# A change to a kernel

A Trainium2 kernel in raw Bass. Each change is traced through the code before it is run; then its result is given, and at the end why.

## The inputs

From the reference program:

~~~python
kernel_name = 'mk_early_fusion_d1_tok_img256_r4_ef3f9c'
~~~

The reference program's inputs, by name, type and shape:

~~~text
x: float32 [64, 64, 64, 1]
txt: float32 [64, 32, 64]
L0_tok_p_w: float32 [32, 3]
L0_tok_p_b: float32 [32]
L0_tok_fw: float32 [4, 2, 32, 32, 12, 12, 2]
L0_tok_w1_w: float32 [4, 32, 32]
L0_tok_w1_b: float32 [4, 32]
L0_tok_w2_w: float32 [4, 32, 32]
L0_tok_w2_b: float32 [4, 32]
L0_tok_q1_w: float32 [4, 32]
L0_tok_q1_b: float32 [4]
L0_tok_q2_w: float32 [1, 4]
L0_tok_q2_b: float32 [1]
L0_ffn_Wg: float32 [64, 8]
L0_ffn_bg: float32 [8]
L0_ffn_bias: float32 [8]
L0_ffn_W1: float32 [8, 64, 128]
L0_ffn_b1: float32 [8, 128]
L0_ffn_W2: float32 [8, 128, 64]
L0_ffn_b2: float32 [8, 64]
~~~

## The kernel

This version passes the check below. Parts that the changes do not touch are left out, as marked.

~~~python
from contextlib import ExitStack
import numpy as np
import concourse.bass as bass
from concourse import mybir
ALU = mybir.AluOpType
ACT = mybir.ActivationFunctionType
AX = mybir.AxisListType
F32 = mybir.dt.float32
F16 = mybir.dt.float16
P = 128
B = 64
S = 64
C = 32
L = 4
MODES = 12
KX = 2 * MODES
MID = 4
OCT = 8
NOCT = C // OCT
N = OCT * B
XP = 16
CH = MODES * B
HC = CH // 2
TXT = 32
SEQ = S + TXT
D = 64
NT = 48
E = 8
HID = 128
T_DB, T_EA, T_D1, T_D2, T_ID, T_BM, T_M32, T_GX, T_GY, T_SEL, T_END = np.cumsum(
    [0, P, 2 * P, 64, 64, P, 16, 32, 32, 1, E * P]).tolist()
def constant_table():
    t = np.zeros((P, T_END), np.float64)
    y = np.arange(S)
    ky = np.arange(MODES)
# ... lines 36 to 39 left out
    for x2 in range(2):
# ... lines 41 to 53 left out
    for x2 in range(2):
# ... lines 55 to 72 left out
def paced(eng, first, lo, hi, last, step):
    for k in range(first, lo):
        step(k, k % 2, k // 2)
    with eng.Fori(lo // 2, hi // 2) as i:
        for p in range(2):
            step(i * 2 + p, p, i)
    for k in range(hi, last):
        step(k, k % 2, k // 2)
def paced4(eng, lo, hi, last, step):
    for k in range(lo):
        step(k, k % 4, k // 2)
    with eng.Fori(lo // 4, hi // 4) as i:
        for q in range(4):
            step(i * 4 + q, q, i * 2 + q // 2)
    for k in range(hi, last):
        step(k, k % 4, k // 2)
def wait_alone(eng, sem, value, passed):
    eng.wait_ge(sem, value)
    if not isinstance(value, int):
        eng.sem_inc(passed, 1)
def inside(k, lo, hi):
    return not isinstance(k, int) or lo <= k < hi
def operator_stage(nc, A, scratch, tokens_out):
    with ExitStack() as ctx:
        def sb(name, shape, dt=F32):
            return ctx.enter_context(nc.sbuf_tensor(name, shape, dt))
        def sem(name):
            return ctx.enter_context(nc.semaphore(name))
        tab = sb("tab", [P, T_SEL])
        spec = sb("spec", [P, MODES, CH])
        field = sb("field", [P, XP * N])
        half = sb("half", [P, XP, N])
# ... lines 105 to 111 stand in the diff
        w1all = sb("w1all", [P, L, P])
        w2all = sb("w2all", [P, L, P])
        w1s = sb("w1s", [P, P])
        w2s = sb("w2s", [P, P])
# ... lines 116 to 125 left out
        q2b = sb("q2b", [32, 1])
        qb = sb("qb", [P, 2])
        dbh = sb("dbh", [P, 2, P], F16)
# ... lines 129 to 140 stand in the diff
        ps_a = [ps[:, 6, :], ps[:, 7, :]]
        ps_w2, ps_mix, ps_w1 = (ps[:, 2 * i:2 * i + 2, 0:HC] for i in range(3))
        def ea(g):
            return tab[:, T_EA + P * g:T_EA + P * (g + 1)]
        def by_octet(ap):
            return ap.rearrange("p (c o b) -> p o c b", c=16, o=OCT)
        def octets_of(ap):
            return ap.rearrange("p (o c b) -> p o c b", c=16, o=OCT)
        d1, d2 = tab[:, T_D1:T_D1 + 64], tab[:, T_D2:T_D2 + 64]
        ident, bmask = tab[:, T_ID:T_ID + P], tab[:, T_BM:T_BM + 16]
        scale, unscale = scl[:, 4:5], scl[:, 5:6]
# ... lines 152 to 170 stand in the diff
        q_act, q2_mm, h_ev, h_st = (sem(n) for n in ("q_act", "q2_mm", "h_ev", "h_st"))
        NCONST = 9 + 4 * 3
        z_d, u_d, t_d, r_d = (scratch[n] for n in ("z", "u", "t", "r"))
# ... lines 174 to 189 left out
        def register(*values):
            return not all(isinstance(v, int) for v in values)
        @block.sync
        def _(sp):
            prime(sp, *u_st)
            def const(dst, src):
                sp.dma_start(dst, src).then_inc(const_ld, 16)
            const(tab[:, :], A["table"][:, 0:T_SEL])
            sp.dma_start(xs, A["xt"]).then_inc(x_ld, 16)
# ... lines 199 to 205 left out
            sp.wait_ge(zeroed, 1)
            const(wg[:, 0, 0:OCT], A["pc"])
            for i in range(4):
                const(w1all[32 * i:32 * i + 32, :, 32 * i:32 * i + 32], A["w1t"].rearrange("l i o -> i l o"))
                const(w2all[32 * i:32 * i + 32, 1:L, 32 * i:32 * i + 32],
                      A["w2t"].rearrange("l i o -> i l o")[:, 0:L - 1, :])
                const(w2all[32 * i:32 * i + MID, 0, 32 * i:32 * i + 32], A["pt"])
            def store_half(m, hb, n):
# ... lines 214 to 245 stand in the diff
                        for s in range(2):
# ... lines 247 to 260 stand in the diff
                    if forward:
                        store_half(m + 1, 0, n)
# ... lines 263 to 292 stand in the diff
            g_ = nc.gpsimd
            g_.memset(w1all[:, :, :], 0.0)
            g_.memset(w2all[:, :, :], 0.0)
            g_.memset(wg[:, 0, :], 0.0).then_inc(zeroed, 1)
            g_.memset(b2all[:, :, :], 0.0)
# ... lines 298 to 360 stand in the diff
            if j % 2 == on:
                eng.wait_ge(x_mm, m * 6 + j + 1)
                if register(m) or m > 0 or j >= 2:
                    eng.wait_ge(r_st[on], m * 96 + 32 * (j // 2))
                copy = nc.scalar.copy if on == 0 else nc.vector.tensor_copy
                copy(rr[:, on, :], ps_a[on]).then_inc(x_ev[on], 1)
# ... lines 367 to 380 stand in the diff
                    if inside(k, 0, XP):
                        if register(m, k) or k >= 2:
                            act.wait_ge(rt_ok[0], m * XP + k - 1)
                            act.wait_ge(rt_ok[1], m * XP + k - 1)
                            if forward:
                                act.wait_ge(y_mm, m * XP + k - 1)
# ... lines 387 to 396 stand in the diff
                                                     scale=unscale).then_inc(r_ok[g], 1)
                    if forward and inside(k, 1, XP + 1):
                        act.wait_ge(y_mm, m * XP + k)
                        if isinstance(k, int) and k in (1, 3) and (register(m) or m > 0):
                            act.wait_ge(t_st[k // 2], m * 64)
                        nc.scalar.copy(octets_of(half[:, k - 1, :]), by_octet(ps_f)).then_inc(y_ev, 1)
# ... lines 403 to 408 left out
            act.wait_ge(x_ld, 16)
            act.wait_ge(zeroed, 3)
            main(0, None, True, False, False)
# ... lines 412 to 423 stand in the diff
                        act.wait_ge(mix_mm, l * MODES + c)
# ... lines 425 to 435 stand in the diff
                    for j in range(6):
                        forward_x_evac(0, l * NOCT + NOCT, j)
            def epilogue():
                act.wait_ge(qb_ok, 1)
                act.wait_ge(q_ad, (1 + L * NOCT) * XP)
                def step(k, p, i):
                    nc.scalar.activation(qacc[:, k, :], qacc[:, k, :], ACT.Relu, bias=qb[:, 0:1]).then_inc(q_act, 1)
# ... lines 443 to 445 left out
        def _(dve):
            prime(dve, a_lo)
            v = nc.vector
            for p in range(2):
                for g in range(2):
                    rc = by_octet(r[:, p, g, :])
# ... lines 452 to 460 left out
            for p in range(2):
                for g in range(2):
                    rc = by_octet(r[:, p, g, :])
# ... lines 464 to 466 left out
            v.tensor_scalar(dbh[:, 0, :], tab[:, T_DB:T_DB + P], 1024.0, None, ALU.mult).then_inc(b_ok, 1)
# ... lines 468 to 474 left out
            v.tensor_copy(q1rep.rearrange("p (a o b) -> p a o b", a=4, b=4),
                          q1t[:, None, :, None].broadcast_to([C, 4, MID, 4])).then_inc(b_ok, 1)
            for i in range(1 + L * NOCT):
                dve.wait_ge(g_mm, i + 1)
                gp = ps_b[0][i % 2][:, 0:MID]
                v.tensor_tensor(gall[:, i, :, :, :], gp[:, None, :, None].broadcast_to([P, 4, MID, 4]),
                                bmask.rearrange("p (a b) -> p a b", a=4)[:, :, None, :].broadcast_to([P, 4, MID, 4]),
                                ALU.mult).then_inc(g_ok, 1)
            v.tensor_scalar(q2m[:, :], tab[:, T_M32:T_M32 + 32], q2c[:, 0:1], None, ALU.mult).then_inc(b_ok, 1)
            dve.wait_ge(qb_mm, 1)
# ... lines 485 to 494 stand in the diff
                    v.tensor_copy(gs[:, :], gall[:, 0, :, :, :].rearrange("p a o b -> p (a o b)")).then_inc(gs_ok, 1)
                else:
                    dve.wait_ge(q_mm, m * XP)
                    v.tensor_copy(gs[:, :], gall[:, bass.ds(m, 1), :, :, :].rearrange("p m a o b -> p (m a o b)")
                                  ).then_inc(gs_ok, 1)
                def step(k, q, i):
                    p = q % 2
                    if inside(k, 1, XP + 1):
                        for g in range(2):
                            dve.wait_ge(r_ok[g], m * XP + k)
                            if g == 0 and (register(m, k) or k >= 3):
                                dve.wait_ge(q_mm, m * XP + k - 2)
                            v.transpose(rt[:, 1 - p, g, :], r[:, 1 - p, g, :]).then_inc(rt_ok[g], 1)
                    if inside(k, 2, XP + 2):
                        dve.wait_ge(q_mm, m * XP + k - 1)
                        if ob is None:
                            v.tensor_copy(qacc[:, k - 2, :], ps_q).then_inc(q_ad, 1)
                        else:
                            v.tensor_tensor(qacc[:, k - 2, :], ps_q, qacc[:, k - 2, :], ALU.add).then_inc(q_ad, 1)
                    if more and inside(k, 1, MODES + 1):
                        low_half(ob + 1, k - 1, (q - 1) % 4)
                    if after and isinstance(k, int) and k >= MODES:
                        forward_x_evac(1, m - 1, k - MODES)
# ... lines 518 to 521 left out
            def scale_of_layer(l):
# ... lines 523 to 530 left out
                v.tensor_reduce(scl[0:1, 1:2], ps_a[0][0:1, 0:P], AX.X, ALU.max).then_inc(one_ok, 1)
# ... lines 532 to 539 left out
            def spectral(l, first):
                if not first:
# ... lines 542 to 548 stand in the diff
                            dve.wait_ge(mix_mm, l * MODES + c - 1)
                            dve.wait_ge(f_cp, l * MODES + c - 1)
                        v.tensor_tensor(fst[:, p, :].rearrange("p (a n) -> p a n", a=2), ps_w2,
                                        spec[:, c, :].rearrange("p (a n) -> p a n", a=2), ALU.add).then_inc(f_new, 1)
                        dve.wait_ge(f_new, (l * MODES + c) * 2 + 1)
                        v.tensor_scalar(fst[:, p, 0:B], fst[:, p, 0:B],
                                        b2all[:, bass.ds(l, 1), bass.ds(c, 1)].rearrange("p l c -> p (l c)"),
# ... lines 556 to 573 stand in the diff
                    for j in range(6):
                        forward_x_evac(1, l * NOCT + NOCT, j)
# ... lines 576 to 582 stand in the diff
        def _(pe):
            prime(pe, a_mm, b_mm)
            mm = nc.tensor.matmul
            pe.wait_ge(const_ld, 16 * NCONST)
            pe.wait_ge(b_ok, 7)
            for i in range(1 + L * NOCT):
                if i >= 2:
                    pe.wait_ge(g_ok, i - 1)
                mm(ps_b[0][i % 2][:, 0:MID], wrep[:, P * i:P * i + P], q1t[:, :], start=True, stop=True).then_inc(g_mm, 1)
# ... lines 592 to 596 left out
            def stage_a(m, ky, p, i):
                pe.wait_ge(a_lo, (m * MODES + ky - 1 if not isinstance(ky, int) or ky >= 2 else m * MODES) + 1)
                rhs = zt[:, ky // 2, :] if isinstance(ky, int) else zt[:, bass.ds(i, 1), :].rearrange("p i n -> p (i n)")
                mm(ps_a[p], ea(p), rhs, start=True, stop=True).then_inc(a_mm, 1)
# ... lines 601 to 624 stand in the diff
                    if forward and inside(k, 1, XP + 1):
                        if register(m, k) or k >= 2:
                            pe.wait_ge(y_ev, m * XP + k - 1)
                        for g in range(2):
                            pe.wait_ge(r_ok[g], m * XP + k)
# ... lines 630 to 640 left out
                    if more and inside(k, 0, MODES):
                        if isinstance(k, int) and k == 0:
                            start_a(ob + 1, gdone_last if not forward else m if first else m - 1)
                        stage_a(ob + 1, k, p, i)
                    if after and isinstance(k, int) and k >= MODES:
                        forward_x(m - 1, k - MODES, ob + 2 if more else ob + 1)
# ... lines 647 to 653 stand in the diff
            for j in range(6):
                forward_x(0, j, 0)
            def spectral(l, first):
                pe.wait_ge(wts, l * 2 + 2)
                m = l * NOCT + 1
                for g in range(2):
# ... lines 660 to 672 stand in the diff
                        pe.wait_ge(f_new, (l * MODES + c) * 2)
# ... lines 674 to 685 stand in the diff
                        pe.wait_ge(zc_ev, l * MODES + c - 1)
                        if register(l, c) or c >= 3:
                            pe.wait_ge(zo_ev, l * MODES + c - 2)
# ... lines 689 to 695 stand in the diff
                mm(ps_a[1][:, 0:1], ones[:, :], scl[0:1, 1:2], start=True, stop=True).then_inc(all_mm, 1)
            def octets(l, forward):
                pe.wait_ge(f_new, l * (2 * MODES) + 2 * MODES)
                pe.wait_ge(zc_ev, l * MODES + MODES)
                pe.wait_ge(zo_ev, l * MODES + MODES)
# ... lines 701 to 709 left out
            def epilogue():
                def step(k, p, i):
                    if not isinstance(k, int) or k >= 2:
                        pe.wait_ge(h_ev, k - 1)
                    pe.wait_ge(q_act, k + 1)
                    mm(ps_a[p][0:32, :], q2m[:, :], qacc[:, k, :], start=True, stop=True).then_inc(q2_mm, 1)
                paced(pe, 0, 2, XP, XP, step)
            layers(pe, octets, spectral, epilogue)
def token_stage(nc, A, h_d, out):
    with ExitStack() as ctx:
        def sb(name, shape, dt=F32):
            return ctx.enter_context(nc.sbuf_tensor(name, shape, dt))
        def sem(name):
            return ctx.enter_context(nc.semaphore(name))
        NG = NT // 4
        NC = NT // 8
        SCALE = 256.0
# ... lines 727 to 734 left out
        zt = fhl[:, 0, :, :, :].rearrange("p t c d -> p (t c d)").bitcast(F32)
# ... lines 736 to 738 left out
        rs = sb("rsum", [P, NT, NC])
# ... lines 740 to 755 left out
        hb = e[:, :, :].rearrange("p a (b n) -> p a b n", b=2)
        hw = sb("hw", [P, 2, 2, 512])
        ps = ctx.enter_context(nc.psum_tensor("ps_tok", [P, 8, 512], F32))
        ld, small, chain, rooted = sem("ld"), sem("small"), sem("chain"), sem("rooted")
        sp_passed = sem("sp_passed_tok")
        to_root, root_ok = sem("to_root"), sem("root_ok")
        idh_ok, split_ok = sem("idh_ok"), sem("split_ok")
        p_mm, p_ev = sem("p_mm"), [sem("p_ev0"), sem("p_ev1")]
        s_mm, exp_ok, fj_ok, pv_mm = (sem(n) for n in ("s_mm", "exp_ok", "fj_ok", "pv_mm"))
        ot_ok, ot_mm, att_ok = (sem(n) for n in ("ot_ok", "ot_mm", "att_ok"))
        z_ok, zt_mm, zt_ok, lg_mm, cw_ok, wt_mm, wt_ok = (sem(n) for n in (
# ... lines 767 to 784 stand in the diff
            for dst, src in (
                    (self32[:, :], A["table"][:, T_SEL:T_END]),
                    (w1[0:64, 0, :, :], A["ew1"].rearrange("e c h -> c e h")),
# ... lines 788 to 792 left out
                sp.dma_start(dst, src).then_inc(small, 16)
            ov = out.rearrange("b (r t) d -> (b r) (t d)", r=2)
            with sp.Fori(0, NC) as q:
                wait_alone(sp, o_ok, q + 1 + 1, sp_passed)
                sp.dma_start(ov[:, bass.ds(q * 8 * D, 8 * D)], tok[:, bass.ds(q * 8, 8), :].rearrange("p t d -> p (t d)")
                             ).then_inc(o_st, 16)
            sp.wait_ge(o_st, 16 * NC)
# ... lines 800 to 810 left out
        def _(dve):
# ... lines 812 to 847 left out
            with dve.Fori(0, NC) as ci:
                def step(j, p, i):
                    if not (isinstance(j, int) and j < 2):
                        dve.wait_ge(pv_mm, ci * NT + j - 1)
                    else:
                        dve.wait_ge(att_ok, ci + 1)
                    v.tensor_copy(fj[:, p, :], f[:, bass.ds(j, 1), :].rearrange("p t d -> p (t d)")
                                  ).then_inc(fj_ok, 1)
# ... lines 856 to 909 left out
            for i in range(NG):
                dve.wait_ge(wt_mm, i + 1)
                cols = slice(512 * i, 512 * i + 512)
                src = ps[0:E, 3 + i % 2, :]
# ... lines 914 to 932 left out
        def _(act):
# ... lines 934 to 941 left out
            with act.Fori(0, NC) as ci:
                def step(j, p, i):
                    act.wait_ge(s_mm, ci * NT + j + 1)
                    if not (isinstance(j, int) and j < 2):
                        act.wait_ge(pv_mm, ci * NT + j - 1)
                    else:
                        act.wait_ge(ot_ok, ci + 1)
                    nc.scalar.activation(e[:, p, :], ps[:, 2 * p:2 * p + 2, :].rearrange("p a n -> p (a n)"), ACT.Exp,
                                         scale=1.0 / (SCALE * SCALE),
                                         accum_out=rs[:, bass.ds(j, 1), bass.ds(ci, 1)].rearrange("p t c -> p (t c)")
                                         ).then_inc(exp_ok, 1)
# ... lines 953 to 969 left out
        def _(pe):
            mm = nc.tensor.matmul
            pe.wait_ge(idh_ok, 1)
            pe.wait_ge(split_ok, 1)
            with pe.Fori(0, NG // 2) as i:
                for p in range(2):
                    pe.wait_ge(p_ev[p], i + 1)
                    for kind in range(3):
                        for t in range(4):
                            src = fhl[:, kind, bass.ds(i * 8 + (4 * p + t), 1), :, :].rearrange("p t c d -> p (t c d)")
# ... lines 980 to 983 left out
            with pe.Fori(0, NC) as ci:
                def step(j, p, i):
                    if inside(j, 0, NT):
                        if not (isinstance(j, int) and j < 2):
                            pe.wait_ge(exp_ok, ci * NT + j - 1 + 1)
                        else:
                            pe.wait_ge(exp_ok, ci * NT + 1)
                        for h in range(2):
                            for kind in range(2):
                                last = mm(ps[:, 2 * p + h, :], x[:, 1 + kind, bass.ds(j * P, P)],
                                          x[:, 0, bass.ds(ci * 1024 + 512 * h, 512)], start=(kind == 0), stop=(kind == 1))
                        last.then_inc(s_mm, 1)
                    if inside(j, 1, NT + 1):
                        pe.wait_ge(exp_ok, ci * NT + j + 1)
                        pe.wait_ge(fj_ok, ci * NT + j)
                        if isinstance(j, int) and j == 1:
                            pe.wait_ge(ot_ok, ci + 1)
                        q = 1 - p
                        for h in range(2):
                            last = mm(ps[64 * h:64 * h + 64, 4, :], fj[:, q, :], e[:, q, 512 * h:512 * h + 512],
                                      start=isinstance(j, int) and j == 1, stop=isinstance(j, int) and j == NT)
                        last.then_inc(pv_mm, 1)
# ... lines 1006 to 1012 left out
            for i in range(NC):
                if i >= 2:
                    pe.wait_ge(zt_ok, i - 1)
                for s in range(4):
                    t = 8 * i + 2 * s
                    src = z[:, t:t + 2, :].rearrange("p t d -> p (t d)")
# ... lines 1019 to 1034 left out
            with pe.Fori(0, NC) as q:
# ... lines 1036 to 1065 left out
                pe.wait_ge(o_ok, q + 1)
                for s in range(4):
                    last = nc.tensor.transpose(ps[:, 7, P * s:P * s + P], ot[:, P * s:P * s + P], idt[:, :])
# ... lines 1069 to 1080 stand in the diff
    import concourse.bacc as _bacc
    from concourse.bass_utils import run_bass_kernel_spmd as _run
    def get(name):
# ... lines 1084 to 1115 left out
    A = {name[3:]: nc.dram_tensor(name, a.shape, mybir.dt.from_np(a.dtype), kind="ExternalInput").ap()
# ... lines 1117 to 1121 left out
~~~

## The check

Each version is built for the chip and then run in the instruction-level simulator with its race detector on. The run must end, and the outputs must be finite and agree with the reference within bounds. A version can fail by a data race, a semaphore race, a deadlock, NaN or inf, wrong values, a read of memory that it has not written, or a refusal by the build. The simulator fills memory that was never written with NaN and refuses most reads of bytes that still belong to an earlier tile.

## Change 1, to the kernel above

~~~diff
--- before.py
+++ after.py
@@ -105,7 +105,7 @@
         qacc = sb("qacc", [P, XP, N])
         zt = sb("zt", [P, MODES // 2, N])
         u = sb("u", [P, 2, 2, 2, N], F16)
-        tt = sb("tt", [P, 2, 2, N])
+        tt = sb("tt", [P, 3, 2, N])
         rr = sb("rr", [P, 2, N])
         r = sb("r", [P, 2, 2, N])
         rt = sb("rt", [P, 2, 2, N])
@@ -129,12 +129,17 @@
         peak = sb("peak", [P, MODES + 1])
         scl = sb("scl", [P, 8])
         ones = sb("ones", [1, P])
-        wch, rs, fst, zc, zo = (field[:, 2 * CH * i:2 * CH * (i + 1)].rearrange("p (s n) -> p s n", s=2)
-                                for i in range(5))
-        f16 = field[:, :].bitcast(F16).rearrange("p (g k n) -> p g k n", g=2, k=XP)
+        fst, zc = (field[:, 2 * CH * i:2 * CH * (i + 1)].rearrange("p (s n) -> p s n", s=2) for i in range(2))
+        zo = field[:, 4 * CH:8 * CH].rearrange("p (s n) -> p s n", s=4)
+        wch, rs = (half[:, :, :].rearrange("p k n -> p (k n)")[:, 4 * CH * i:4 * CH * (i + 1)].rearrange(
+            "p (s n) -> p s n", s=4) for i in range(2))
+        f16 = field[:, :].bitcast(F16).rearrange("p (k g n) -> p k g n", g=2, k=XP)
+        u_first = [u[:, 0, :, :, :], u[:, 1, :, :, :]] + [
+            b[:, p, :, :].rearrange("p g n -> p (g n)").bitcast(F16).rearrange("p (h y n) -> p h y n", h=2, y=2)
+            for b in (r, rt) for p in range(2)]
         wrep = half[0:C, 0:5, :].rearrange("p k n -> p (k n)")[:, 0:(1 + L * NOCT) * P]
         q1rep = half[0:C, 5, 0:64]
-        xs = tt[:, :, :, :].rearrange("p s y n -> p (s y n)").rearrange("p (x b) -> p x b", b=B)
+        xs = tt[:, 0:2, :, :].rearrange("p s y n -> p (s y n)").rearrange("p (x b) -> p x b", b=B)
         ps = ctx.enter_context(nc.psum_tensor("ps", [P, 8, 512], F32))
         ps_b = [[ps[:, 2 * p + g, :] for g in range(2)] for p in range(2)]
         ps_q, ps_f = ps[:, 4, :], ps[:, 5, :]
@@ -152,19 +157,19 @@
         const_ld, zeroed, x_ld = sem("const_ld"), sem("zeroed"), sem("x_ld")
         sp_passed, pool_passed, pe_passed = sem("sp_passed"), sem("pool_passed"), sem("pe_passed")
         g_mm, g_ok, b_ok, qb_mm, qb_ok = (sem(n) for n in ("g_mm", "g_ok", "b_ok", "qb_mm", "qb_ok"))
-        w_ld, rs_ld = [sem("w_ld0"), sem("w_ld1")], [sem("rs_ld0"), sem("rs_ld1")]
+        w_ld, rs_ld = ([sem(f"{n}{i}") for i in range(4)] for n in ("w_ld", "rs_ld"))
         w_neg, w2_mm, f_new, f_cp = (sem(n) for n in ("w_neg", "w2_mm", "f_new", "f_cp"))
         mix_mm, zc_ev, w1_mm, zo_ev, wts = (sem(n) for n in ("mix_mm", "zc_ev", "w1_mm", "zo_ev", "wts"))
         zo_peak = sem("zo_peak")
         peak_ok, row_mm, one_ok, all_mm, scale_ok = (sem(n) for n in (
             "peak_ok", "row_mm", "one_ok", "all_mm", "scale_ok"))
-        z_st = [sem("z_st0"), sem("z_st1")]
+        z_st = [sem(f"z_st{i}") for i in range(4)]
         zt_ld, a_mm, a_hi, a_lo = (sem(n) for n in ("zt_ld", "a_mm", "a_hi", "a_lo"))
         u_st, ut_ld, b_mm = [sem("u_st0"), sem("u_st1")], [sem("ut_ld0"), sem("ut_ld1")], sem("b_mm")
         r_ok, rt_ok = ([sem(f"{n}{g}") for g in range(2)] for n in ("r_ok", "rt_ok"))
         q_mm, q_ad, y_mm, y_ev = (sem(n) for n in ("q_mm", "q_ad", "y_mm", "y_ev"))
         t_st = [sem("t_st0"), sem("t_st1")]
-        tt_ld = [sem("tt_ld0"), sem("tt_ld1")]
+        tt_ld = [sem(f"tt_ld{i}") for i in range(3)]
         x_mm, x_ev = sem("x_mm"), [sem("x_ev0"), sem("x_ev1")]
         r_st = [sem("r_st0"), sem("r_st1")]
         gs_ok = sem("gs_ok")
@@ -214,32 +219,52 @@
                 wait_alone(sp, y_ev, m * XP + 8 * (hb + 1), sp_passed)
                 for g in range(2):
                     for x2 in range(2):
-                        row, x0 = 64 * g + 24 * x2, 32 * g + 16 * hb + x2
-                        dst = t_d[bass.ds(n * S + x0, 8, 2), :, :, :].rearrange("k r y n -> (r y) k n")
+                        row, x0 = 64 * g + 24 * x2, 32 * hb + 2 * g + x2
+                        dst = t_d[bass.ds(n * S + x0, 8, 4), :, :, :].rearrange("k r y n -> (r y) k n")
                         sp.dma_start(dst, half[row:row + 24, 8 * hb:8 * hb + 8, :]).then_inc(t_st[hb], 16)
+            def tt_load(m, n, j):
+                if j == 0:
+                    for hb in range(2):
+                        wait_alone(sp, t_st[hb], m * 64 + 64, sp_passed)
+                if register(m) or m > 0 or j >= 3:
+                    wait_alone(sp, x_mm, m * 6 + j - 2, sp_passed)
+                for ri in range(2):
+                    sp.dma_start(tt[64 * ri:64 * ri + 64, j % 3, :, :],
+                                 t_d[bass.ds(n * S, S), ri, 2 * j:2 * j + 2, :]).then_inc(tt_ld[j % 3], 16)
             store_half(0, 0, 0)
             store_half(0, 1, 0)
+            sp.wait_ge(r_ok[0], XP)
+            sp.wait_ge(r_ok[1], XP)
+            for j in range(6):
+                tt_load(0, 0, j)
             def spectral(l, first):
-                if not first:
-                    wait_alone(sp, b_mm, l * (2 * XP * NOCT) + 1, sp_passed)
-                def load(c, p, i):
-                    if register(l, c) or c >= 2:
-                        wait_alone(sp, mix_mm, l * MODES + c - 1, sp_passed)
-                    sp.dma_start(wch[:, p, :], A["fwt"][l, :, c, :]).then_inc(w_ld[p], 16)
-                    if isinstance(c, int) and c == 0:
-                        for s in range(2):
-                            wait_alone(sp, r_st[s], 96 if first else l * (96 * NOCT) + 96, sp_passed)
+                def w_load(c, q):
+                    sp.dma_start(wch[:, q, :], A["fwt"][l, :, c, :]).then_inc(w_ld[q], 16)
+                def rs_load(c, q):
                     for h in range(2):
                         for ri in range(2):
                             row, n = 64 * h + 32 * ri, (OCT if first else C)
                             src = r_d[0:n, KX * ri + MODES * h + c, :]
-                            sp.dma_start(rs[row:row + n, p, :], src).then_inc(rs_ld[p], 16)
-                paced(sp, 0, 2, MODES, MODES, load)
+                            sp.dma_start(rs[row:row + n, q, :], src).then_inc(rs_ld[q], 16)
+                def load(c, q, i):
+                    if isinstance(c, int) and c < 4:
+                        rs_load(c, q)
+                    else:
+                        wait_alone(sp, w2_mm, l * MODES + c - 3, sp_passed)
+                        rs_load(c, q)
+                        wait_alone(sp, mix_mm, l * MODES + c - 3, sp_passed)
+                        w_load(c, q)
+                for c in range(4):
+                    w_load(c, c)
+                for s in range(2):
+                    wait_alone(sp, r_st[s], 96 if first else l * (96 * NOCT) + 96, sp_passed)
+                paced4(sp, 4, 12, MODES, load)
             def octets(l, forward):
-                def u_store(n, bt):
+                def u_store(n, bt, src=None):
                     m = l * NOCT + n
                     wait_alone(sp, a_lo, m * MODES + 2 * bt + 2 + 1, sp_passed)
-                    sp.dma_start(u_d[bass.ds(n * P, P), :, 2 * bt:2 * bt + 2, :], u[:, bt % 2, :, :, :]).then_inc(u_st[bt % 2], 16)
+                    sp.dma_start(u_d[bass.ds(n * P, P), :, 2 * bt:2 * bt + 2, :],
+                                 u[:, bt % 2, :, :, :] if src is None else src).then_inc(u_st[bt % 2], 16)
                 def field_load(n, b, first):
                     m = l * NOCT + n
                     if b == 0:
@@ -247,14 +272,18 @@
                             wait_alone(sp, u_st[s], m * 48 + 48 + 1, sp_passed)
                     if not first:
                         wait_alone(sp, b_mm, m * (2 * XP) + (16 * b - 16 + 1), sp_passed)
-                    for g in range(2):
-                        for x2 in range(2):
-                            for ri in range(2):
-                                row, x0 = 48 * x2 + 24 * ri, n * P + S * ri + 32 * g + 16 * b + x2
-                                src = u_d[bass.ds(x0, 8, 2), :, :, :].rearrange("k s y n -> (s y) k n")
-                                sp.dma_start(f16[row:row + 24, g, 8 * b:8 * b + 8, :], src).then_inc(ut_ld[b], 16)
+                    for x2 in range(2):
+                        for ri in range(2):
+                            row, x0 = 48 * x2 + 24 * ri, n * P + S * ri + 32 * b + x2
+                            src = u_d[bass.ds(x0, 16, 2), :, :, :].rearrange("x s y n -> (s y) x n")
+                            dst = f16[row:row + 24, 8 * b:8 * b + 8, :, :].rearrange("p k g n -> p (k g) n")
+                            sp.dma_start(dst, src).then_inc(ut_ld[b], 16)
                 def main(n, more, after):
                     m = l * NOCT + n
+                    back = after and forward
+                    if back:
+                        for j in range(3):
+                            tt_load(m, n - 1, j)
                     if more:
                         for bt in range(3):
                             u_store(n + 1, bt)
@@ -263,30 +292,35 @@
                     if more:
                         for bt in range(3, 6):
                             u_store(n + 1, bt)
+                    if back:
+                        tt_load(m, n - 1, 3)
+                    if more:
                         field_load(n + 1, 0, False)
+                    if back:
+                        tt_load(m, n - 1, 4)
+                        tt_load(m, n - 1, 5)
+                    if more:
                         field_load(n + 1, 1, False)
                     if forward:
                         store_half(m + 1, 1, n)
                 for bt in range(6):
-                    u_store(0, bt)
+                    u_store(0, bt, u_first[bt])
                 wait_alone(sp, f_cp, l * MODES + MODES, sp_passed)
-                for s in range(2):
-                    wait_alone(sp, z_st[s], l * (64 * 6) + 64 * 6, sp_passed)
+                for s in range(4):
+                    wait_alone(sp, z_st[s], l * 192 + 192, sp_passed)
                 for b in range(2):
                     field_load(0, b, True)
                 in_layer(sp, main)
+                if forward:
+                    for j in range(6):
+                        tt_load(l * NOCT + NOCT, NOCT - 1, j)
             def epilogue():
                 sp.wait_ge(h_ev, XP)
-                hd = tokens_out.rearrange("(c b) (g k x) (a y) -> g x a b k c y", b=4, g=2, k=XP, a=2)
-                for g in range(2):
-                    for x2 in range(2):
-                        for a in range(2):
-                            row = 16 * g + 8 * x2 + 4 * a
-                            for b in range(4):
-                                sp.dma_start(hd[g, x2, a, b:b + 1],
-                                             half[row + b:row + b + 1, :, :].rearrange("p k (c y) -> p k c y", y=32)
-                                             ).then_inc(h_st, 16)
-                sp.wait_ge(h_st, 16 * 32)
+                for b in range(4):
+                    sp.dma_start(tokens_out[:, :, b, :].rearrange("c k (a y) -> a (c k) y", y=32),
+                                 half[b:b + 29:4, :, :].rearrange("p k n -> p (k n)").rearrange(
+                                     "p (m y) -> p m y", y=32)).then_inc(h_st, 16)
+                sp.wait_ge(h_st, 16 * 4)
             layers(sp, octets, spectral, epilogue)
         @block.gpsimd
         def _(pool):
@@ -298,63 +332,38 @@
             g_.memset(peak[:, :], 0.0)
             g_.memset(ones[:, :], 1.0)
             g_.memset(zt[:, :, :], 0.0)
-            g_.memset(field[:, 0:XP * N // 2], 0.0)
-            g_.memset(field[:, XP * N // 2:], 0.0)
             g_.memset(spec[:, 0:6, :], 0.0)
             g_.memset(spec[:, 6:12, :], 0.0).then_inc(zeroed, 1)
-            def forward_x(m, n, new_modes):
-                for s in range(2):
-                    wait_alone(pool, t_st[s], m * 64 + 64, pool_passed)
-                def load(j):
-                    if register(m) or m > 0 or j >= 2:
-                        wait_alone(pool, x_mm, m * 6 + j - 1, pool_passed)
-                    for ri in range(2):
-                        pool.dma_start(tt[64 * ri:64 * ri + 64, j % 2, :, :], t_d[bass.ds(n * S, S), ri, 2 * j:2 * j + 2, :]
-                                       ).then_inc(tt_ld[j % 2], 16)
-                for j in range(2):
-                    load(j)
+            def new_modes_store(m, new_modes):
                 for j in range(6):
-                    if j + 2 < 6:
-                        load(j + 2)
                     wait_alone(pool, x_ev[j % 2], m * 3 + j // 2 + 1, pool_passed)
                     for g in range(2):
                         dst = new_modes[:, :, 64 * (2 * j + g):64 * (2 * j + g) + 64].rearrange("o k b -> k o b")
                         pool.dma_start(dst, rr[64 * g:64 * g + 48, j % 2, :].rearrange("p (o b) -> p o b", o=OCT)
                                        ).then_inc(r_st[j % 2], 16)
-            forward_x(0, 0, r_d[0:OCT])
+            new_modes_store(0, r_d[0:OCT])
             def spectral(l, first):
-                def step(c, p, i):
+                def step(c, q, i):
                     wait_alone(pool, zo_ev, l * MODES + c + 1, pool_passed)
                     for h in range(2):
                         for ri in range(2):
                             row = 64 * h + 32 * ri
-                            pool.dma_start(z_d[:, KX * ri + MODES * h + c, :], zo[row:row + 32, p, :]
-                                           ).then_inc(z_st[p], 16)
-                paced(pool, 0, 2, MODES, MODES, step)
+                            pool.dma_start(z_d[KX * ri + MODES * h + c, :, :, :].rearrange("y o b -> o y b"),
+                                           zo[row:row + 32, q, :].rearrange("p (y b) -> p y b", b=B)
+                                           ).then_inc(z_st[q], 16)
+                paced4(pool, 4, 12, MODES, step)
             def octets(l, forward):
-                def zt_load(n):
-                    m = l * NOCT + n
-                    if register(m) or m > 0:
-                        wait_alone(pool, a_mm, m * MODES + 1, pool_passed)
-                    src = z_d[bass.ds(n * OCT, OCT)]
+                for s in range(4):
+                    wait_alone(pool, z_st[s], l * 192 + 192, pool_passed)
+                with pool.Fori(0, NOCT) as n:
+                    wait_alone(pool, a_mm, (l * NOCT + n) * MODES + 1, pool_passed)
+                    src = z_d[:, :, bass.ds(n * OCT, OCT), :].rearrange("k (i g) o b -> g k i (o b)", g=2)
                     for g in range(2):
-                        for i in range(6):
-                            ky = 2 * i + g
-                            pool.dma_start(zt[64 * g:64 * g + 48, i, :].rearrange("p (o b) -> p o b", o=OCT),
-                                           src[:, :, B * ky:B * ky + B].rearrange("o k b -> k o b")
-                                           ).then_inc(zt_ld, 16)
+                        pool.dma_start(zt[64 * g:64 * g + 48, :, :], src[g]).then_inc(zt_ld, 16)
                     pool.dma_start(zt[48:49, 0, :], A["b1w"][bass.ds(l, 1), bass.ds(n * N, N)]).then_inc(zt_ld, 16)
-                for s in range(2):
-                    wait_alone(pool, z_st[s], l * (64 * 6) + 64 * 6, pool_passed)
-                zt_load(0)
-                zt_load(1)
-                with pool.Fori(1, NOCT - 1) as n:
-                    zt_load(n + 1)
-                    if forward:
-                        forward_x(l * NOCT + n, n - 1, r_d[bass.ds((n - 1) * OCT, OCT)])
                 if forward:
-                    for n in range(NOCT - 1, NOCT + 1):
-                        forward_x(l * NOCT + n, n - 1, r_d[(n - 1) * OCT:n * OCT])
+                    with pool.Fori(0, NOCT) as n:
+                        new_modes_store(l * NOCT + 1 + n, r_d[bass.ds(n * OCT, OCT)])
             layers(pool, octets, spectral, lambda: None)
         def forward_x_evac(on, m, j):
             eng = nc.scalar if on == 0 else nc.vector
@@ -367,14 +376,12 @@
         @block.scalar
         def _(act):
             prime(act, a_hi)
-            def high_half(m, ky, q):
+            def high_half(m, ky, q, to=None):
                 act.wait_ge(a_mm, m * MODES + ky + 1 + 1)
-                if isinstance(ky, int) and ky < 4:
-                    if register(m) or m > 0:
-                        act.wait_ge(u_st[q // 2], m * 48 + 1)
-                else:
-                    act.wait_ge(u_st[q // 2], m * 48 + (ky - q) * 4 + 1)
-                nc.scalar.activation(u[:, q // 2, 0, q % 2, :], ps_a[q % 2], ACT.Copy, scale=scale).then_inc(a_hi, 1)
+                if to is None:
+                    act.wait_ge(u_st[q // 2], m * 48 + ((ky - q) * 4 + 1))
+                    to = u[:, q // 2, :, :, :]
+                nc.scalar.activation(to[:, 0, q % 2, :], ps_a[q % 2], ACT.Copy, scale=scale).then_inc(a_hi, 1)
             def main(m, ob, forward, more, after):
                 def step(k, q, i):
                     p = q % 2
@@ -387,10 +394,10 @@
                         for g in range(2):
                             if ob is None:
                                 rc = by_octet(r[:, p, g, :])
-                                nc.scalar.copy(rc[:, 0], xs[:, bass.ds(k + XP * g, 1), :].rearrange(
+                                nc.scalar.copy(rc[:, 0], xs[:, bass.ds(k * 2 + g, 1), :].rearrange(
                                     "p x (c b) -> p (x c) b", b=4))
                                 nc.scalar.activation(rc[:, 1], rc[:, 3], ACT.Copy,
-                                                     scale=tab[:, bass.ds(k + (T_GX + XP * g), 1)]).then_inc(r_ok[g], 1)
+                                                     scale=tab[:, bass.ds(k * 2 + (T_GX + g), 1)]).then_inc(r_ok[g], 1)
                             else:
                                 act.wait_ge(b_mm, (ob * XP + k) * 2 + g + 1 + 1)
                                 nc.scalar.activation(by_octet(r[:, p, g, :]), octets_of(ps_b[p][g]), ACT.Relu,
@@ -412,12 +419,8 @@
             for j in range(6):
                 forward_x_evac(0, 0, j)
             def spectral(l, first):
-                def step(c, p, i):
-                    if inside(c, 0, MODES):
-                        act.wait_ge(w_ld[p], (l * 6 + i) * 16 + 16)
-                        for h in range(2):
-                            rows = wch[64 * h + 32:64 * h + 64, p, :].rearrange("p (m o) -> p m o", o=64)[:, :, 0:C]
-                            nc.scalar.mul(rows, rows, -1.0).then_inc(w_neg, 1)
+                def step(c, q, i):
+                    p = q % 2
                     if inside(c, 1, MODES + 1):
                         act.wait_ge(f_new, (l * MODES + c) * 2)
                         nc.scalar.copy(spec[:, c - 1, :], fst[:, 1 - p, :]).then_inc(f_cp, 1)
@@ -425,11 +428,16 @@
                         if register(l, c) or c >= 3:
                             act.wait_ge(w1_mm, l * MODES + c - 2)
                         nc.scalar.copy(zc[:, 1 - p, :].rearrange("p (a n) -> p a n", a=2), ps_mix).then_inc(zc_ev, 1)
-                paced(act, 0, 4, 12, 14, step)
+                    if inside(c, 0, MODES):
+                        act.wait_ge(w_ld[q], l * 48 + ((c - q) * 4 + 16))
+                        for h in range(2):
+                            rows = wch[64 * h + 32:64 * h + 64, q, :].rearrange("p (m o) -> p m o", o=64)[:, :, 0:C]
+                            nc.scalar.mul(rows, rows, -1.0).then_inc(w_neg, 1)
+                paced4(act, 4, 12, 14, step)
             def octets(l, forward):
                 act.wait_ge(scale_ok, l + 1)
                 for ky in range(MODES):
-                    high_half(l * NOCT, ky, ky % 4)
+                    high_half(l * NOCT, ky, ky % 4, u_first[ky // 2])
                 in_layer(act, lambda n, more, after:
                          main(l * NOCT + n + 1, l * NOCT + n, forward, more, after and forward))
                 if forward:
@@ -485,10 +493,11 @@
             v.tensor_reduce(qb[:, 1:2], ps_q[:, 0:L], AX.X, ALU.add).then_inc(b_ok, 1)
             dve.wait_ge(b_ok, 9)
             v.tensor_tensor(qb[:, 0:1], qb[:, 1:2], q1b[:, :], ALU.add).then_inc(qb_ok, 1)
-            def low_half(m, ky, q):
+            def low_half(m, ky, q, to=None):
                 dve.wait_ge(a_hi, m * MODES + ky + 1 + 1)
-                v.scalar_tensor_tensor(out=u[:, q // 2, 1, q % 2, :], in0=ps_a[q % 2], scalar=scale,
-                                       in1=u[:, q // 2, 0, q % 2, :], op0=ALU.mult, op1=ALU.subtract).then_inc(a_lo, 1)
+                to = u[:, q // 2, :, :, :] if to is None else to
+                v.scalar_tensor_tensor(out=to[:, 1, q % 2, :], in0=ps_a[q % 2], scalar=scale,
+                                       in1=to[:, 0, q % 2, :], op0=ALU.mult, op1=ALU.subtract).then_inc(a_lo, 1)
             def main(m, ob, forward, more, after):
                 if ob is None:
                     dve.wait_ge(g_ok, 1 + L * NOCT)
@@ -542,7 +551,8 @@
                     dve.wait_ge(w1_mm, l * MODES)
                 v.tensor_copy(w1s[:, :], w1all[:, bass.ds(l, 1), :].rearrange("p l o -> p (l o)")).then_inc(wts, 1)
                 v.tensor_copy(w2s[:, :], w2all[:, bass.ds(l, 1), :].rearrange("p l o -> p (l o)")).then_inc(wts, 1)
-                def step(c, p, i):
+                def step(c, q, i):
+                    p = q % 2
                     if inside(c, 0, MODES):
                         dve.wait_ge(w2_mm, l * MODES + c + 1)
                         if register(l, c) or c >= 2:
@@ -556,18 +566,19 @@
                                         None, ALU.add).then_inc(f_new, 1)
                     if inside(c, 2, MODES + 2):
                         dve.wait_ge(w1_mm, l * MODES + c - 1)
-                        if register(l, c) or c >= 4:
-                            dve.wait_ge(z_st[p], (l * 6 + i) * 64 - 64)
-                        v.tensor_copy(zo[:, p, :].rearrange("p (a n) -> p a n", a=2), ps_w1).then_inc(zo_ev, 1)
+                        q2 = (q - 2) % 4
+                        if register(l, c) or c >= 6:
+                            dve.wait_ge(z_st[q2], l * 192 + (c - 2 - q2) * 16)
+                        v.tensor_copy(zo[:, q2, :].rearrange("p (a n) -> p a n", a=2), ps_w1).then_inc(zo_ev, 1)
                         dve.wait_ge(zo_ev, l * MODES + c - 1)
-                        v.tensor_reduce(peak[:, bass.ds(c - 2, 1)], zo[:, p, :], AX.X, ALU.max,
+                        v.tensor_reduce(peak[:, bass.ds(c - 2, 1)], zo[:, q2, :], AX.X, ALU.max,
                                         apply_absolute_value=True).then_inc(zo_peak, 1)
-                paced(dve, 0, 4, 12, 14, step)
+                paced4(dve, 4, 12, 14, step)
                 dve.wait_ge(zo_peak, l * MODES + MODES)
                 scale_of_layer(l)
             def octets(l, forward):
                 for ky in range(MODES):
-                    low_half(l * NOCT, ky, ky % 4)
+                    low_half(l * NOCT, ky, ky % 4, u_first[ky // 2])
                 in_layer(dve, lambda n, more, after:
                          main(l * NOCT + n + 1, l * NOCT + n, forward, more, after and forward))
                 if forward:
@@ -576,7 +587,10 @@
             def epilogue():
                 def step(k, p, i):
                     dve.wait_ge(q2_mm, k + 1)
-                    v.tensor_scalar(half[0:32, k, :], ps_a[p][0:32, :], q2b[:, 0:1], None, ALU.add).then_inc(h_ev, 1)
+                    dst = half[0:32, :, :].rearrange("p k n -> p (k n)").rearrange("p (c k y) -> p k c y", c=16, k=XP)
+                    v.tensor_scalar(dst[:, bass.ds(k, 1), :, :].rearrange("p k c y -> p (k c) y"),
+                                    ps_a[p][0:32, :].rearrange("p (c y) -> p c y", c=16),
+                                    q2b[:, 0:1], None, ALU.add).then_inc(h_ev, 1)
                 paced(dve, 0, 0, XP, XP, step)
             layers(dve, octets, spectral, epilogue)
         @block.tensor
@@ -601,24 +615,24 @@
             def forward_x(m, j, adone):
                 if j < 2 and (register(adone) or adone > 0):
                     pe.wait_ge(a_lo, adone * MODES + j)
-                pe.wait_ge(tt_ld[j % 2], m * 96 + 32 * (j // 2) + 32)
+                pe.wait_ge(tt_ld[j % 3], m * 64 + 32 * (j // 3) + 32)
                 if register(m) or m > 0 or j >= 2:
                     pe.wait_ge(x_ev[j % 2], m * 3 + j // 2)
                 for g in range(2):
-                    last = mm(ps_a[j % 2][64 * g:64 * g + 64, :], d2, tt[:, j % 2, g, :], start=True, stop=True)
+                    last = mm(ps_a[j % 2][64 * g:64 * g + 64, :], d2, tt[:, j % 3, g, :], start=True, stop=True)
                 last.then_inc(x_mm, 1)
             def main(m, ob, forward, more, after, first=True):
                 def step(k, q, i):
                     p = q % 2
                     if ob is not None and inside(k, 0, XP):
                         if isinstance(k, int) and k in (0, 3):
-                            pe.wait_ge(ut_ld[k // 3], ob * 128 + 128)
+                            pe.wait_ge(ut_ld[k // 3], ob * 64 + 64)
                         for g in range(2):
                             if not isinstance(k, int) or k >= 2:
                                 pe.wait_ge(r_ok[g], m * XP + k - 1)
                             else:
                                 pe.wait_ge(r_ok[g], m * XP)
-                            rhs = f16[0:96, g, bass.ds(k, 1), :].rearrange("p k n -> p (k n)")
+                            rhs = f16[0:96, bass.ds(k, 1), g, :].rearrange("p k n -> p (k n)")
                             for s in range(2):
                                 last = mm(ps_b[p][g], dbh[0:96, s, :], rhs, start=(s == 0), stop=(s == 1))
                             last.then_inc(b_mm, 1)
@@ -647,7 +661,7 @@
                 paced4(pe, 4, 12, 18, step)
             gdone_last = (L - 1) * NOCT + 1
             def start_a(m, gdone):
-                pe.wait_ge(zt_ld, m * (16 * 13) + 16 * 13)
+                pe.wait_ge(zt_ld, m * (16 * 3) + 16 * 3)
                 for par in range(2):
                     pe.wait_ge(x_ev[par], gdone * 3)
             main(0, None, True, False, False)
@@ -660,13 +674,14 @@
                     pe.wait_ge(r_ok[g], m * XP)
                 pe.wait_ge(q_ad, m * XP)
                 pe.wait_ge(y_ev, m * XP)
-                def step(c, p, i):
+                def step(c, q, i):
+                    p = q % 2
                     if inside(c, 0, MODES):
-                        pe.wait_ge(rs_ld[p], (l * 6 + i) * 64 + 64)
+                        pe.wait_ge(rs_ld[q], l * 192 + ((c - q) * 16 + 64))
                         if register(l, c) or c >= 1:
                             pe.wait_ge(f_new, (l * MODES + c) * 2)
                         for a in range(2):
-                            last = mm(ps_w2[:, a, :], w2s[:, :], rs[:, p, HC * a:HC * a + HC], start=True, stop=True)
+                            last = mm(ps_w2[:, a, :], w2s[:, :], rs[:, q, HC * a:HC * a + HC], start=True, stop=True)
                         last.then_inc(w2_mm, 1)
                     if inside(c, 1, MODES + 1):
                         pe.wait_ge(w_neg, (l * MODES + c) * 2)
@@ -674,12 +689,11 @@
                         if register(l, c) or c >= 2:
                             pe.wait_ge(zc_ev, l * MODES + c - 1)
                         pe.sem_inc(pe_passed, 1)
-                        q = 1 - p
                         for ky in range(MODES):
                             for h in range(2):
                                 rows = slice(64 * h, 64 * h + 64)
                                 last = mm(ps_mix[rows, ky // 6, B * (ky % 6):B * (ky % 6) + B],
-                                          wch[rows, q, 64 * ky:64 * ky + 64], fst[rows, q, B * ky:B * ky + B],
+                                          wch[rows, (q - 1) % 4, 64 * ky:64 * ky + 64], fst[rows, 1 - p, B * ky:B * ky + B],
                                           start=True, stop=True)
                         last.then_inc(mix_mm, 1)
                     if inside(c, 2, MODES + 2):
@@ -689,7 +703,7 @@
                         for a in range(2):
                             last = mm(ps_w1[:, a, :], w1s[:, :], zc[:, p, HC * a:HC * a + HC], start=True, stop=True)
                         last.then_inc(w1_mm, 1)
-                paced(pe, 0, 4, 12, 14, step)
+                paced4(pe, 4, 12, 14, step)
                 pe.wait_ge(peak_ok, l * 7 + 2)
                 nc.tensor.transpose(ps_a[0][0:1, 0:P], scl[:, 0:1], ident).then_inc(row_mm, 1)
                 pe.wait_ge(one_ok, l + 1)
@@ -767,18 +781,18 @@
             "z_ok", "zt_mm", "zt_ok", "lg_mm", "cw_ok", "wt_mm", "wt_ok"))
         h_mm, h_ok, wb_mm, hw_ok, y_mm, y_ok, yt_mm, o_ok, o_st = (sem(n) for n in (
             "th_mm", "th_ok", "wb_mm", "hw_ok", "ty_mm", "ty_ok", "yt_mm", "o_ok", "o_st"))
-        N_LD, N_SMALL = 4, 11
+        N_LD, N_SMALL = 10, 11
         def prime(eng, *sems):
             for s in sems:
                 eng.sem_inc(s, 1)
         block = ctx.enter_context(nc.Block())
         @block.sync
         def _(sp):
-            hv = h_d.rearrange("b x y -> b (x y)")
             tv = A["txt"].rearrange("b s d -> b (s d)")
             tf = tok[:, :, :].rearrange("p t d -> p (t d)")
-            sp.dma_start(tf[0:P:2, :], hv[:, 0:NT * D]).then_inc(ld, 16)
-            sp.dma_start(tf[1:P:2, 0:16 * D], hv[:, NT * D:S * D]).then_inc(ld, 16)
+            for b in range(4):
+                sp.dma_start(tf[2 * b:2 * b + 121:8, :], h_d[:, 0:12, b, :]).then_inc(ld, 16)
+                sp.dma_start(tf[2 * b + 1:2 * b + 122:8, 0:16 * D], h_d[:, 12:16, b, :]).then_inc(ld, 16)
             sp.dma_start(tf[1:P:2, 16 * D:], tv).then_inc(ld, 16)
             sp.dma_start(idt[:, :], A["table"][:, T_ID:T_ID + P]).then_inc(ld, 16)
             sp.wait_ge(rooted, 1)
@@ -1069,12 +1083,12 @@
                 last.then_inc(yt_mm, 1)
 def build_kernel(nc, A, out):
     scratch = {
-        "z": nc.dram_tensor("modes_scratch", [C, 2 * KX, CH], F32).ap(),
+        "z": nc.dram_tensor("modes_scratch", [2 * KX, MODES, C, B], F32).ap(),
         "r": nc.dram_tensor("new_modes_scratch", [C, 2 * KX, CH], F32).ap(),
         "u": nc.dram_tensor("inverse_scratch", [NOCT * P, 2, MODES, N], F16).ap(),
         "t": nc.dram_tensor("forward_scratch", [NOCT * S, 2, MODES, N], F32).ap(),
     }
-    h_d = nc.dram_tensor("h_scratch", [B, S, S], F32).ap()
+    h_d = nc.dram_tensor("h_scratch", [16, XP, 4, 4 * S], F32).ap()
     operator_stage(nc, A, scratch, h_d)
     token_stage(nc, A, h_d, out)
 def kernel(**inputs):
~~~

### Trace

1. The diff, in order.
- Buffers: `tt` goes from 2 to 3 slots. `wch` and `rs` move from `field` to `half`, 4 slots each. `fst`, `zc` and a 4-slot `zo` stay in `field`. `f16` becomes (k g n). `u_first` aliases `u`, `r` and `rt`.
- Semaphores: `w_ld`, `rs_ld` and `z_st` become 4 each, `tt_ld` becomes 3.
- SP: `store_half` rows remapped. `tt_load` is new on SP. Spectral loads use `paced4`. `u_store` takes a source, `field_load` is merged, and the epilogue store is reshaped.
- Pool: `field` memsets removed. `forward_x` is cut down to `new_modes_store`. The `zt` loads and the stores become two separate loops.
- ACT, DVE, PE: indices follow the new slots. `high_half` and `low_half` take `to`. The epilogue writes (c k y).
- Token stage: `N_LD` = 10, new loads of `h_d`. Scratch `z` and `h_scratch` are reshaped.

2. Image row mapping. `field_load` reads x = 32b + x2 + 2j for j = 0..15, with j = 2k' + g, so x = 4k + 2g + x2. `store_half` uses `32 * hb + 2 * g + x2` with step 4, which is the same map. `xs` and the GX column use `k * 2 + g`, the pair index 2k + g. For k=3, g=1, x2=0 all give x=14. Consistent.

3. Do `wch` and `rs` fit in `half`, and what do the unloaded `rs` rows hold? Four slots are 4*768 = 3072 elements, two sets are 6144, and `half` has 16*512 = 8192. In layer 0 only 8 rows per 32-row block are loaded, while the matmul reads all 128. ACT wrote `half[:, k - 1, :]` on all partitions in `main(0, ...)`, so those rows hold forward results. The w2 rows beyond MID come from `g_.memset(w2all[:, :, :], 0.0)`, so they contribute zero. The overwrite by `w_load` follows `wait_alone(sp, t_st[hb], m * 64 + 64, sp_passed)` in `tt_load`, so the stores have finished reading `half`.

4. `tt` slots. Load j overwrites the slot of j-3 and waits for x_mm ≥ 6m + j - 2, the count once that matmul is done. For m=1, j=0 this is 4, meaning m=0's j=3 is done. Each slot gets two loads of 32 per m, so PE's `m * 64 + 32 * (j // 3) + 32` is 64m+32 and then 64m+64. For m=0 the `xs` alias is protected by `sp.wait_ge(r_ok[0], XP)` and its partner.

5. `u_first`. `r[:, p]` is 1024 fp32, or 2048 fp16 = 2*2*512. Three stores on one `u_st` may now be in flight, but SP then waits for `m * 48 + 48 + 1`, the full sum. ACT overwrites `r` only after b_mm, which follows `ut_ld`, which follows that wait. `u_first` writes start after `scale_ok`, behind all earlier reads.

6. Spectral counts. A slot serves 3 steps per layer: `w_ld` 48, `rs_ld` 3*64 = 192, `z_st` 3*64 = 192. For c=4, q=0, l=0 PE waits rs_ld ≥ 16*4+64 = 128, the second load. For c=6, q2=0 DVE waits z_st ≥ 64. For c=11, q=3, w_ld ≥ 48. All match.

7. Epilogue and token load. Partition 4*a8 + b maps to offset 32*a8 of the 256 in `h_scratch`, where a8 = 4g + 2x2 + a. Batch 4c + b goes to token partition 8c + 2b, as `2 * b:2 * b + 121:8` gives. The destination is [16, 3072] and the source [16, 12, 256]: equal counts, different ranks. The Trainium skill does not say whether the builder accepts that, so no finding rests on it. There are 8 + 2 = 10 loads.

8. Pool order within a layer. The old code alternated: `zt_load(n + 1)` and then `forward_x(l * NOCT + n, n - 1, ...)` inside one Fori. The new code runs `with pool.Fori(0, NOCT) as n:` over all eight `zt` loads, and only then `with pool.Fori(0, NOCT) as n:` over `new_modes_store`. Can the first loop finish without any increment from the second?

9. Pool by hand, layer 0, with `a_mm` primed to 1. The wait is a_mm ≥ 12n + 1.
- n=0: 1, met.
- n=1: 13, met by stage_a(0).
- n=2: 25, met by stage_a(1) in PE's main for octet 0.
- n=3: 37, met by stage_a(2) in the main for octet 1, k = 0..11.
- n=4: 49 needs stage_a(3), which is issued in the main for octet 2.

So PE must get through octet 1.

10. Octet 1 at k = 12..17, where `after` holds. The in_layer lines are left out, but SP loads `tt_load(m, n - 1, j)` under `after`, and only octet 7 is handled after the layer. The old Pool loop also paired m = n with n-1 from n = 1. PE runs `forward_x(m - 1, k - MODES, ...)`, with m-1 = 1.
- `x_ev[0]` starts at 3 from m=0. `r_st[0]` stands at 96 from `new_modes_store(0, ...)`: 3 stores of j, two DMAs of 16 each.
- k=12, j=0: ACT's evacuation waits r_st[0] ≥ 1*96 + 0 = 96, met. `x_ev[0]` becomes 4.
- k=14, j=2: PE waits x_ev[0] ≥ 3+1 = 4, met, and issues. ACT then waits r_st[0] ≥ 96+32 = 128.
- That 128 needs `new_modes_store(1, ...)` at j=0, in Pool's second loop.
- k=16, j=4: PE waits x_ev[0] ≥ 5, which ACT has not given.

11. Could anything else supply `r_st`? The printed increments are only in `new_modes_store`, on Pool. `rr` has one slot per parity, so the wait is a real guard. It applies because `register(m) or m > 0` holds. DVE's j=3 sticks the same way on `r_st[1]` ≥ 128.

12. The cycle: Pool waits at n=4 for a_mm ≥ 49. PE cannot reach octet 2 because it waits for `x_ev[0]` at k=16 of octet 1. ACT waits for `r_st[0]` ≥ 128, and that store sits behind Pool's first loop. The Pool queue is strict FIFO, so nothing passes the blocked wait. SP's `tt_load` only adds waits on `t_st` and `x_mm`. Layer 0 has `forward` true, since later layers need its new modes.

13. Weighing. The slot counts, aliases and row maps close. The rank mismatch in the token load is unsettled. The Pool loop split makes a circular wait in the first layer that no schedule avoids, before any output is produced. The forecast is a hang.

Verdict before the run: it deadlocks (chance of passing: 4 in 100).

### Result

The version passed the check.

## Why change 1 passed

A near version deadlocked:

~~~text
DeadlockException: Deadlock detected!
simulate(): machine quiescent with 6 timeline(s) still parked — deadlock:
  Core 0: PE waits for SP, SP waits for DVE, DVE waits for ACT, ACT waits for PE.
  The program has branches, so an instruction said to be still to come may never run.
  Core 0: PE is stuck at I-6825 (RegisterAlu, just before kernel.py:637): ut_ld0 (Sem144) is 64 and must be >= 128. SP I-338 (DMACopy, kernel.py:280) adds 16 on each pass of its loop, and SP is stuck in that loop at I-353; 23 more instructions would add to it.
[cut]
~~~

From that version to this one:

~~~diff
--- before.py
+++ after.py
@@ -627,5 +627,5 @@
                     if ob is not None and inside(k, 0, XP):
                         if isinstance(k, int) and k in (0, 3):
-                            pe.wait_ge(ut_ld[k // 3], ob * 128 + 128)
+                            pe.wait_ge(ut_ld[k // 3], ob * 64 + 64)
                         for g in range(2):
                             if not isinstance(k, int) or k >= 2:
~~~

The riskiest count is `ut_ld`. The new `field_load` loops over `x2` and `ri` only, since one DMA now carries both `g`. Each call for a given `b` issues 2 × 2 DMAs of 16, so it adds 64 where the old triple loop added 128. The consumer now waits `pe.wait_ge(ut_ld[k // 3], ob * 64 + 64)`: 64 for octet 0, 128 for octet 1.

The near version kept `ob * 128 + 128`. Its run stopped with "ut_ld0 (Sem144) is 64 and must be >= 128". That is octet 0's full supply against the old threshold. PE then blocked, and ACT, DVE and SP formed the cycle behind it. The rule comes from the code: a wait for all loads on this unprimed semaphore must equal 16 times the DMAs issued on it by then. The message agrees: it reports 64 for octet 0's four DMAs.

The split Pool loops also hold. `NOCT = C // OCT` is 32 // 8 = 4, so `pool.Fori(0, NOCT)` ends at n=3. In layer 0 that trip waits `a_mm` ≥ 37. The primed 1 plus `stage_a` for octets 0, 1 and 2 gives 37, reached in octet 1 by k=11. Pool then enters `new_modes_store(l * NOCT + 1 + n, ...)`, which supplies the `r_st[0]` ≥ 128 that ACT waits for at k=14; its own first wait, `x_ev[0]` ≥ 4, is met by ACT's evacuation at k=12.

On a chip. No chip run of this version is shown, and a pass in the simulator leaves that open.

The trace in hindsight. Step 8 went wrong with "all eight `zt` loads", and steps 9 to 13 built on it, including the stuck waits in steps 10 and 11 and the circular wait in step 13. The number of octets was assumed, although the header prints `C = 32`, `OCT = 8` and `NOCT = C // OCT`, which is 4. The trip n=4 with `a_mm` ≥ 49 does not exist in layer 0. Step 9's own figures show n=3 met by `stage_a(2)` in octet 1, after which Pool leaves the loop and the claimed cycle is gone. Step 10 repeats the slip with "only octet 7 is handled after the layer"; it is octet 3.

No step recounted `ut_ld`. Step 5 only names it in a chain, and step 6 checks `w_ld`, `rs_ld` and `z_st`. The near version failed exactly there. Counting the DMAs in `field_load`, 4 × 16 = 64 per `b`, against `ob * 64 + 64` would have closed it before the run.

To carry over. When interleaved loops are split, work out the trip count from the printed constants and check that the last trip's wait is met before the second loop's increments are needed. When DMAs are merged, recount every threshold on their semaphore.
